# A change to a kernel

A Trainium2 kernel in raw Bass. Each change is traced through the code before it is run; then its result is given, and at the end why.

## The inputs

From the reference program:

~~~python
kernel_name = 'mk_flamingo_gated_d4_seqx_r8_73b3b2'
~~~

The reference program's inputs, by name, type and shape:

~~~text
x: float32 [8, 128, 512]
ctx_4096: float32 [8, 128, 512]
mask_Bx1x4096_ff1: float32 [8, 1, 512]
g_xattn: float32 [4]
g_ffn: float32 [4]
L0_xattn_Wq: float32 [64, 128]
L0_xattn_bq: float32 [64]
L0_xattn_Wk: float32 [64, 128]
L0_xattn_bk: float32 [64]
L0_xattn_Wv: float32 [64, 128]
L0_xattn_bv: float32 [64]
L0_xattn_Wo: float32 [128, 64]
L0_xattn_bo: float32 [128]
L0_ffn_w1: float32 [1376, 512]
L0_ffn_w2: float32 [1376, 512]
L0_ffn_w3: float32 [512, 1376]
L1_ffn_W_org: float32 [512, 512]
L1_ffn_lora_down: float32 [8, 512, 64]
L1_ffn_lora_up: float32 [8, 64, 512]
L1_ffn_lora_keys: float32 [8, 128]
L1_ffn_Wq: float32 [128, 512]
L2_xattn_Wq: float32 [1536, 512]
L2_xattn_Wk: float32 [384, 512]
L2_xattn_Wv: float32 [384, 512]
L2_xattn_Wo: float32 [512, 1536]
L2_ffn_W_base: float32 [512, 512]
L2_ffn_b_base: float32 [512]
L2_ffn_W_router: float32 [8, 512]
L2_ffn_A: float32 [8, 16, 512]
L2_ffn_B: float32 [8, 512, 16]
L3_xattn_wq: float32 [512, 512]
L3_xattn_wk: float32 [128, 512]
L3_xattn_wv: float32 [128, 512]
L3_xattn_wo: float32 [512, 512]
L3_xattn_ln_w: float32 [512]
L3_ffn_w_gate: float32 [1376, 512]
L3_ffn_w_up: float32 [1376, 512]
L3_ffn_w_down: float32 [512, 1376]
~~~

## The kernel

This version passes the check below. Parts that the changes do not touch are left out, as marked.

~~~python
from contextlib import ExitStack
import numpy as np
import concourse.bass as bass
from concourse import mybir
F32 = mybir.dt.float32
F16 = mybir.dt.float16
BF16 = mybir.dt.bfloat16
U32 = mybir.dt.uint32
ALU = mybir.AluOpType
ACT = mybir.ActivationFunctionType
AX = mybir.AxisListType
P = 128
NB = 8
# ... lines 14 to 16 left out
def after(eng, sem, value):
    eng.wait_ge(sem, value)
    if not isinstance(value, int):
        eng.sem_inc(PASSED[str(eng.engine)], 1)
PASSED = {}
class Chip:
    def __init__(self, nc, ctx, args, out):
# ... lines 24 to 32 left out
        self.ident16 = sb("ident16", [P, P], BF16)
# ... lines 34 to 51 left out
    def sb(self, name, shape, dt=F32, ctx=None):
        return (ctx or self.ctx).enter_context(self.nc.sbuf_tensor(name, shape, dt))
    def sem(self, name, ctx=None):
        if ctx is None:
            return self.ctx.enter_context(self.nc.semaphore(name))
# ... lines 57 to 64 left out
        self.s_l1f = self.sem("l1_ffn_weights_landed")
        self.s_l2a = self.sem("l2_attention_weights_landed")
        self.s_l2f = self.sem("l2_ffn_weights_landed")
        self.s_l3a = self.sem("l3_attention_weights_landed")
    def x_at(self, b):
        return self.x[:, bass.ds(b, 1), :].rearrange("p a n -> p (a n)")
# ... lines 71 to 76 stand in the diff
    stats, mv, rstd = chip.ln_stats, chip.ln_mv, chip.ln_rstd
    h_n = chip.hall[:, :].rearrange("p (b n) -> p b n", b=NB)
    h_t = chip.hall[:, :].rearrange("p (k t) -> p k t", k=KT)
    with ExitStack() as ctx:
        if transposed:
            hn = scratch if scratch is not None else chip.sb("ln_h" + tag, [P, 2, D], F32, ctx)
            ps = ctx.enter_context(nc.psum_tensor("ln_ps" + tag, [P, 2, D], F32))
        with nc.Block() as block:
# ... lines 85 to 90 left out
            def _(dve):
# ... lines 92 to 108 left out
                if not transposed:
                    with dve.Fori(0, NB) as b:
# ... lines 111 to 117 left out
                with dve.Fori(1, NB // 2) as pair:
# ... lines 119 to 129 left out
                if rms:
                    pool.wait_ge(sem["meanvar_ready"], base["meanvar_ready"] + NB + 3)
                    nc.gpsimd.tensor_tensor(chip.ln_rms[:], mv[:, :, 1], chip.ln_mhalf[:], ALU.pow)\
                      .then_inc(sem["rstd_ready"], 1)
                if prepare:
                    prepare(pool)
# ... lines 136 to 141 stand in the diff
                            mm = nc.tensor.transpose(ps[:, u, k * P:(k + 1) * P], hn[:, u, k * P:(k + 1) * P],
                                                     chip.ident[:])
                        mm.then_inc(sem["transposed"], 1)
                    with pe.Fori(1, NB // 2) as pair:
                        for u in range(2):
                            b = pair * 2 + u
                            after(pe, sem["h_ready"], b + (base["h_ready"] + 1))
                            after(pe, sem["stored"], b + (base["stored"] - 1))
                            for k in range(KT):
                                mm = nc.tensor.transpose(ps[:, u, k * P:(k + 1) * P], hn[:, u, k * P:(k + 1) * P],
# ... lines 152 to 154 left out
                def _(act):
                    with act.Fori(0, NB // 2) as pair:
                        for u in range(2):
                            b = pair * 2 + u
                            after(act, sem["transposed"], b + (base["transposed"] + 1))
                            nc.scalar.copy(h_t[:, :, bass.ds(b * P, P)],
                                           ps[:, u, :].rearrange("p (k t) -> p k t", k=KT))\
# ... lines 162 to 171 left out
    def __init__(self, chip, sem, name="next"):
        self.chip, self.base = chip, chip.ln_counts["stats_ready"]
# ... lines 174 to 191 left out
        chip = self.chip
# ... lines 193 to 196 left out
        chip = self.chip
# ... lines 198 to 200 left out
def load_inputs(chip, loads, constants, zeroed, s_zero):
    nc, a = chip.nc, chip.args
    with ExitStack() as ctx:
        ones = chip.sb("ones_f", [P, P], F32, ctx)
        with nc.Block() as block:
# ... lines 206 to 216 left out
            def _(pool):
# ... lines 218 to 220 left out
                for m in (chip.ident, chip.ident16):
# ... lines 222 to 229 left out
            def _(dve):
# ... lines 231 to 233 left out
                with dve.Fori(0, NB) as b:
# ... lines 235 to 239 left out
def l0_attention(chip):
    nc, a = chip.nc, chip.args
    h_n = chip.hall[:, :].rearrange("p (b n) -> p b n", b=NB)
    with ExitStack() as ctx:
# ... lines 244 to 299 left out
        s_x = sem("x_updated")
# ... lines 301 to 330 left out
        with ExitStack() as pctx:
            ps = lambda n, s, d=F32: pctx.enter_context(nc.psum_tensor("a0_" + n, s, d))
            pproj = ps("proj", [P, 2, D])
            psa = ps("sa", [P, 2, D])
            pst = ps("st", [P, 2, D])
            pmix = ps("mix", [P, D])
            po = ps("o", [P, D])
            with nc.Block() as block:
                @block.tensor
                def _(pe):
# ... lines 341 to 358 left out
                    def scores(b, s, m):
# ... lines 360 to 366 left out
                        for e in banks:
                            one = slice(rows[e].start, rows[e].start + 1)
                            nc.tensor.matmul(psa[:, e, :], ones16[one, :], mrow[one, s, :], start=True, stop=False,
                                             skip_group_check=True)
                        for n in range(WN):
                            c = slice(n * P, (n + 1) * P)
                            for e in banks:
                                mm = nc.tensor.matmul(psa[:, e, c], qk[rows[e], s, t, c], qk[rows[e], s, 2 + t, c],
                                                      start=False, stop=True, skip_group_check=True)
# ... lines 376 to 380 left out
                    def scores_t(b, s, m):
# ... lines 382 to 387 left out
                        for n in range(WN):
                            c = slice(n * P, (n + 1) * P)
                            for e in banks:
                                nc.tensor.matmul(pst[:, e, c], qk[rows[e], s, 2 + t, c], qk[rows[e], s, t, c],
                                                 start=(n == 0), stop=False, skip_group_check=True)
                            for e in banks:
                                one = slice(rows[e].start, rows[e].start + 1)
                                nc.tensor.matmul(pst[:, e, c], mrow[one, s, c], ones16[one, :],
                                                 start=False, stop=False, skip_group_check=True)
                            for e in banks:
                                mm = nc.tensor.matmul(pst[:, e, c], sel8[rows[e], 4 * t + n, :], nmt[rows[e], :],
                                                      start=False, stop=True, skip_group_check=True)
                        mm.then_inc(s_st, 1)
                    def pv(b, s, k):
# ... lines 402 to 404 left out
                        for n in range(WN):
                            c = slice(n * P, (n + 1) * P)
                            mm = nc.tensor.matmul(po[:, c], vpad[:, s, n, k * P:(k + 1) * P], pt[:, k % 4, c],
                                                  start=(k == 0 and n == 0), stop=(k == H0 - 1),
                                                  skip_group_check=True)
# ... lines 410 to 417 left out
                    def step(b, s, last=False):
                        n = b + 1
                        if not last:
                            proj(n, 0)
                            proj(n, 1)
                        scores_t(b, s, 0)
                        if not last:
                            proj(n, 2)
                        scores_t(b, s, 1)
                        pv(b, s, 0)
                        if not last:
                            proj(n, 3)
                        pv(b, s, 1)
                        scores_t(b, s, 2)
                        if not last:
                            v_proj(n)
                            scores(n, 1 - s, 0)
                        pv(b, s, 2)
                        pv(b, s, 3)
                        scores_t(b, s, 3)
                        if not last:
                            scores(n, 1 - s, 1)
                        pv(b, s, 4)
                        pv(b, s, 5)
                        if not last:
                            scores(n, 1 - s, 2)
                        pv(b, s, 6)
                        if not last:
                            scores(n, 1 - s, 3)
                        pv(b, s, 7)
                        if not last:
                            maxima_as_rows(n)
                    first(0, 0)
                    with pe.Fori(0, NB // 2 - 1) as pair:
# ... lines 452 to 456 left out
                def _(act):
# ... lines 458 to 474 left out
                    def step(b, last=False):
                        if not last:
                            biased(b + 1, 0)
                            static_ctx(b + 1)
                            biased(b + 1, 1)
                        for k in range(H0):
                            exponentials(b, k)
                            if k in (1, 3) and not last:
                                biased(b + 1, 2 + k // 2)
                        after(act, s_pv, b * 8 + 8)
                        after(act, s_o, b + 1)
                        nc.scalar.copy(oraw[:, :], po[:, :]).then_inc(s_or, 1)
# ... lines 487 to 490 left out
                    with act.Fori(0, NB - 1) as b:
# ... lines 492 to 495 left out
                def _(dve):
# ... lines 497 to 539 left out
                    with dve.Fori(0, NB // 2 - 1) as pair:
# ... lines 541 to 546 left out
            with nc.Block() as block:
                @block.scalar
                def _(act):
                    with act.Fori(0, NB // 2) as pair:
# ... lines 551 to 556 left out
                def _(pe):
                    pe.sem_inc(s_y, 2)
                    with pe.Fori(0, NB // 2) as pair:
                        for u in range(2):
                            b = pair * 2 + u
                            after(pe, s_gel, b + 1)
                            after(pe, s_x, b + 1)
# ... lines 564 to 566 left out
                def _(dve):
                    dve.sem_inc(s_x, 2)
                    with dve.Fori(0, NB // 2) as pair:
                        for u in range(2):
# ... lines 571 to 576 left out
                            nc.vector.scalar_tensor_tensor(out=chip.x_at(b), in0=tmp[:, u, :],
                                                           scalar=chip.tanh_g[:, 0:1], in1=chip.x_at(b),
                                                           op0=ALU.mult, op1=ALU.add).then_inc(s_x, 1)
                            row_stats(chip, dve, b, s_x, b + 3)
# ... lines 581 to 600 left out
def l0_ffn(chip):
# ... lines 602 to 614 left out
    with ExitStack() as ctx:
        sb = lambda n, s, d=F32: chip.sb("f0_" + n, s, d, ctx)
        sem = lambda n: chip.sem("f0_" + n, ctx)
        ps = lambda n, s, d=F32: ctx.enter_context(nc.psum_tensor("f0_" + n, s, d))
# ... lines 619 to 646 left out
        s_x = sem("x_updated")
# ... lines 648 to 658 left out
        first_norm = NextNorm(chip, sem, "first")
# ... lines 660 to 663 left out
        psum, pt = ps("sum", [P, 3, D]), ps("tr", [P, D])
        pg, pu = ps("gate", [P, 2, D]), ps("up", [P, 2, D])
        rows = lambda m: MLAST if isinstance(m, int) and m == MT - 1 else P
        blocks = lambda t: t.rearrange("p (g e) -> p g e", e=64)
        per_block = lambda t, n: t.rearrange("p (g a) -> p g a", a=1).broadcast_to([P, n, 64])
        with nc.Block() as block:
            @block.sync
            def _(sp):
                for dst, src, landed in first_loads:
                    sp.dma_start(dst, src).then_inc(landed, 16)
                with sp.Fori(1, MT // 2) as i:
# ... lines 675 to 697 left out
            def _(pe):
# ... lines 699 to 708 left out
                def level(m, k, first=False):
# ... lines 710 to 715 left out
                    for j in range(3):
                        mm = nc.tensor.matmul(psum[:, j, :], diag[:, k, :], side[:, k % RING, j * D:(j + 1) * D],
                                              start=(k == 0), stop=(k == LEVELS - 1), skip_group_check=True)
# ... lines 719 to 728 left out
                def gemm(m, u, idx):
# ... lines 730 to 733 left out
                    mm = nc.tensor.matmul((pg, pu)[w][0:r, g, :], wt[:, u, w, k, 0:r], h_t[:, k, g * D:(g + 1) * D],
                                          start=(k == 0), stop=(k == KT - 1), skip_group_check=True)
                    if k == KT - 1:
                        mm.then_inc(s_u if w else s_g, 1)
                def step(m, u):
                    for k in range(LEVELS):
                        level(m + 1, k)
                        if k % 3 == 2:
                            gemm(m, u, k // 3)
                    for idx in (5, 6, 7):
                        gemm(m, u, idx)
                    transposed(m + 1, 0)
                    for idx in (8, 9, 10):
                        gemm(m, u, idx)
                    transposed(m + 1, 1)
                    for idx in range(11, 16):
                        gemm(m, u, idx)
# ... lines 751 to 771 left out
                with pe.Fori(0, (MT - 3) // 2) as i:
# ... lines 773 to 780 left out
                for i in range(NB):
                    if i in (0, NB // 2):
                        pe.wait_ge(s_h, 2 * MT + 1 + i // (NB // 2))
                    if i >= 2:
                        pe.wait_ge(s_x, i - 1)
# ... lines 786 to 791 left out
            def _(act):
# ... lines 793 to 798 left out
                def w3_scaled(m, u):
                    after(act, s_used, m * LEVELS + (LEVELS + RING))
                    after(act, s_ams, m + 1)
                    for g in range((LAST3 if isinstance(m, int) and m == MT - 1 else D) // 64):
                        to = q3[:, bass.ds(m * D + 64 * g, 64)] if not isinstance(m, int) else \
# ... lines 804 to 814 left out
                def step(m, u):
                    silu(m, 0)
                    w3_scaled(m + 1, 1 - u)
                    stored(m + 1, 1 - u, 0)
                    stored(m + 1, 1 - u, 1)
                    silu(m, 1)
# ... lines 821 to 833 left out
                with act.Fori(0, (MT - 3) // 2) as i:
# ... lines 835 to 843 left out
            def _(dve):
# ... lines 845 to 874 left out
                def product(m, g):
# ... lines 876 to 878 left out
                    out = hid[0:r, m, g * D:(g + 1) * D] if isinstance(m, int) else \
                        hid[0:r, bass.ds(m, 1), g * D:(g + 1) * D].rearrange("p a n -> p (a n)")
                    nc.vector.tensor_tensor(out, pu[0:r, g, :], sil[0:r, g, :], ALU.mult).then_inc(s_h, 1)
                def step(m, u, landed, more=True):
                    sides(m + 1, 1 - u, range(0, 5))
                    if not (isinstance(m, int) and m == 0):
                        product(m - 1, 1)
                    sides(m + 1, 1 - u, range(5, LEVELS))
                    if more:
                        maxima(m + 2, u, landed)
                    scaled(m + 1, 1 - u)
                    if more:
                        normalized(m + 2, u)
                    product(m, 0)
# ... lines 893 to 909 left out
                with dve.Fori(0, (MT - 3) // 2) as i:
# ... lines 911 to 916 left out
                for b in range(NB):
                    dve.wait_ge(s_d, b + 1)
                    nc.vector.scalar_tensor_tensor(out=chip.x_at(b), in0=psum[:, b % 2, :], scalar=chip.tanh_g[:, 4:5],
                                                   in1=chip.x_at(b), op0=ALU.mult, op1=ALU.add).then_inc(s_x, 1)
                    row_stats(chip, dve, b, s_x, b + 1)
# ... lines 922 to 963 left out
def l1_attention(chip):
# ... lines 965 to 967 left out
    with ExitStack() as ctx:
        sb = lambda n, s, d=F32: chip.sb("a1_" + n, s, d, ctx)
        sem = lambda n: chip.sem("a1_" + n, ctx)
        ps = lambda n, s, d=F32: ctx.enter_context(nc.psum_tensor("a1_" + n, s, d))
        ptr, pout = ps("ps_tr", [P, 2, D]), ps("ps_out", [P, 2, KT, D // 2])
        pkv, py = ps("ps_kv", [P, 4, P]), ps("ps_y", [P, D])
# ... lines 974 to 997 left out
        s_x = sem("x_updated")
        with nc.Block() as block:
# ... lines 1000 to 1014 left out
            def _(act):
                with act.Fori(0, NB // 2) as pair:
# ... lines 1017 to 1021 left out
                                             ACT.Exp, bias=nmx[:, bass.ds(b, 1)], accum_out=ksum[:, bass.ds(b, 1)])\
                          .then_inc(s_ek, 1)
                    for u in range(2):
                        b = pair * 2 + u
                        after(act, s_out, b + 1)
                        nc.scalar.activation(eq[:, u, :], h_n[:, bass.ds(b, 1), :].rearrange("p a n -> p (a n)"),
# ... lines 1028 to 1033 stand in the diff
                def keys_transposed(pair):
                    for u in range(2):
                        after(pe, s_ek, pair * 2 + (u + 1))
                        for k in range(KT):
                            mm = nc.tensor.transpose(ptr[:, u, k * P:(k + 1) * P], ek[:, u, k * P:(k + 1) * P],
                                                     chip.ident[:])
# ... lines 1040 to 1057 left out
                def transposed_back(pair):
                    for u in range(2):
                        b = pair * 2 + u
                        after(pe, s_t, b + 1)
                        after(pe, s_x, b + 1)
                        for k in range(KT):
                            mm = nc.tensor.transpose(py[:, k * P:(k + 1) * P], tmp[:, u, k * P:(k + 1) * P],
# ... lines 1065 to 1067 left out
                with pe.Fori(0, NB // 2 - 1) as pair:
# ... lines 1069 to 1076 left out
            def _(dve):
                dve.sem_inc(s_x, 1)
# ... lines 1079 to 1097 left out
                def normalized(pair):
                    for u in range(2):
# ... lines 1100 to 1103 left out
                        nc.vector.tensor_tensor(tmp[:, u, :].rearrange("p (k g e) -> p k g e", k=KT, g=H1),
                                                pout[:, u, :, 0:P].rearrange("p k (g e) -> p k g e", g=H1),
                                                drec[:, u, :, :].rearrange("p k (g a) -> p k g a", a=1)
                                                .broadcast_to([P, KT, H1, C1]), ALU.mult).then_inc(s_t, 1)
                def updated(pair):
                    for u in range(2):
                        b = pair * 2 + u
                        after(dve, s_y, b + 1)
                        nc.vector.scalar_tensor_tensor(out=chip.x_at(b), in0=py[:, :], scalar=chip.tanh_g[:, 1:2],
                                                       in1=chip.x_at(b), op0=ALU.mult, op1=ALU.add).then_inc(s_x, 1)
                        row_stats(chip, dve, b, s_x, b + 2)
                def step(pair, further, more=True):
                    key_values(pair)
                    if further:
                        maxima(pair + 2)
                    if more:
                        keys_stored(pair + 1)
                    normalized(pair)
                    updated(pair)
# ... lines 1123 to 1130 left out
                with dve.Fori(0, NB // 2 - 2) as pair:
# ... lines 1132 to 1135 left out
def l1_ffn(chip):
# ... lines 1137 to 1141 left out
    with ExitStack() as ctx:
        sb = lambda n, s, d=F32: chip.sb("f1_" + n, s, d, ctx)
        sem = lambda n: chip.sem("f1_" + n, ctx)
        ps = lambda n, s, d=F32: ctx.enter_context(nc.psum_tensor("f1_" + n, s, d))
        norm = NextNorm(chip, sem)
        psc, phl, pout = ps("ps_score", [P, D]), ps("ps_hl", [P, KT, D]), ps("ps_out", [P, 2, D])
        ptn = ps("ps_norm", [P, D])
# ... lines 1149 to 1175 left out
        s_x = sem("x_updated")
        per_batch = lambda t, n: t[:, :].rearrange("p (b a) -> p b a", a=1).broadcast_to([t.shape[0], NB, n])
        with nc.Block() as block:
# ... lines 1179 to 1184 left out
            def _(pe):
# ... lines 1186 to 1204 left out
                def outputs(b):
                    if b >= 2:
                        pe.wait_ge(s_x, b - 1)
# ... lines 1208 to 1243 left out
            def _(dve):
# ... lines 1245 to 1248 left out
                nc.vector.scalar_tensor_tensor(out=qk[:, :, :], in0=pq.rearrange("p (b a) -> p b a", a=1)
                                               .broadcast_to([P, NB, E1]), scalar=1.0 / P / float(P) ** 0.5,
                                               in1=keys.rearrange("p (a e) -> p a e", a=1).broadcast_to([P, NB, E1]),
# ... lines 1252 to 1262 left out
                for half in range(2):
                    r = slice(64 * half, 64 * half + 64)
                    nc.vector.tensor_tensor(cc[r, :, :], e8[r, :, :].rearrange("p b (t h) -> p b t h", h=2)[:, :, :, half],
                                            er[r, :].rearrange("p (b a) -> p b a", a=1).broadcast_to([64, NB, KT]),
                                            ALU.mult).then_inc(s_cc, 1)
                dve.wait_ge(s_cc, 2)
                def scaled(b):
# ... lines 1270 to 1272 left out
                    nc.vector.tensor_tensor(hl[:, b % HALF, :, :], phl[:, :, (b % HALF) * P:(b % HALF + 1) * P],
                                            cc[:, b, :].rearrange("p (t a) -> p t a", a=1).broadcast_to([P, KT, P]),
                                            ALU.mult).then_inc(s_hl, 1)
                def updated(b):
                    dve.wait_ge(s_y, b + 1)
                    nc.vector.scalar_tensor_tensor(out=chip.x_at(b), in0=pout[:, b % 2, :], scalar=chip.tanh_g[:, 5:6],
                                                   in1=chip.x_at(b), op0=ALU.mult, op1=ALU.add).then_inc(s_x, 1)
                    row_stats(chip, dve, b, s_x, b + 1)
# ... lines 1281 to 1297 left out
class MxRounder:
    def __init__(self, nc, width, buf, sem, in_place=False):
        self.nc, nb = nc, width // MXB
        self.am, self.mlow = buf("largest_power", nb, F32), buf("least_m", nb, F32)
        self.lim, self.nlim = buf("limit", nb, BF16), buf("minus_limit", nb, BF16)
        self.ex = buf("exponents", width, F32)
        self.ma = self.ex if in_place else buf("m", width, F32)
        if not in_place:
            self.t1 = buf("shifted", width, F32)
            self.t2 = buf("rounded", width, BF16)
# ... lines 1308 to 1312 left out
    def per_block(self, t, r, c):
        return t[0:r, 0:c // MXB].rearrange("p (g a) -> p g a", a=1).broadcast_to([r, c // MXB, MXB])
# ... lines 1315 to 1317 left out
    def scales(self, dve, count, r, c, mbits):
# ... lines 1319 to 1321 left out
        after(dve, self.s_ex, count + 1)
        nc.vector.tensor_reduce(am, self.ex[0:r, 0:c].rearrange("p (g e) -> p g e", e=MXB), AX.X, ALU.max)\
          .then_inc(self.s_am, 1)
        after(dve, self.s_am, count + 1)
# ... lines 1326 to 1329 left out
    def magic(self, dve, count, r, c, mbits):
        blk = lambda t: t[0:r, 0:c].rearrange("p (g e) -> p g e", e=MXB)
        after(dve, self.s_sc, count * 3 + 3)
# ... lines 1333 to 1335 left out
    def shift(self, dve, count, src, r, c, t1=None, t2=None):
# ... lines 1337 to 1339 left out
        after(dve, self.s_ma, count + 1)
        nc.vector.tensor_tensor(t1, src, ma, ALU.add).then_inc(self.s_t1, 1)
        after(dve, self.s_t1, count * 3 + 1)
        nc.vector.tensor_tensor(t2, t1, ma, ALU.subtract).then_inc(self.s_t1, 1)
    def clip(self, dve, count, out, r, c, s_done, t2=None):
# ... lines 1345 to 1347 left out
        after(dve, self.s_t1, count * 3 + 2)
        nc.vector.tensor_tensor(t2, t2, self.per_block(self.lim, r, c), ALU.min).then_inc(self.s_t1, 1)
        after(dve, self.s_t1, count * 3 + 3)
        nc.vector.tensor_tensor(blk(out), t2, self.per_block(self.nlim, r, c), ALU.max).then_inc(s_done, 1)
    def whole(self, dve, count, src, out, r, c, mbits, s_done):
        self.powers(dve, src, r, c)
        self.scales(dve, count, r, c, mbits)
        self.magic(dve, count, r, c, mbits)
        self.shift(dve, count, src, r, c)
        self.clip(dve, count, out, r, c, s_done)
# ... lines 1358 to 1361 left out
def l2_attention(chip):
# ... lines 1363 to 1369 left out
    with ExitStack() as ctx:
# ... lines 1371 to 1389 left out
        def place(name, width, dt):
            at = 1 if width == WDC else 0
            region, start = spare[at]
            words = -(-width // (2 if dt == BF16 else 1))
            spare[at] = (region, start + words)
            buf = region[:, start:start + words]
            return buf.bitcast(BF16)[:, 0:width] if dt == BF16 else buf
# ... lines 1397 to 1421 left out
        s_x = sem("x_updated")
# ... lines 1423 to 1426 left out
        ps = lambda n, s, d=F32: ctx.enter_context(nc.psum_tensor("a2_ps_" + n, s, d))
        pst, pb, po, py = ps("st", [P, KV2, D]), ps("b", [P, 2, D]), ps("o", [P, D]), ps("y", [P, D])
# ... lines 1429 to 1431 left out
        with nc.Block() as block:
            @block.sync
            def _(sp):
# ... lines 1435 to 1448 left out
                with sp.Fori(1, NB) as j:
# ... lines 1450 to 1456 left out
            def _(pe):
# ... lines 1458 to 1475 left out
                def values(b, part, free=None):
# ... lines 1477 to 1479 left out
                    for k in range(KT):
                        mm = nc.tensor.matmul(py[:, 0:KV2 * HD2], (cs, hs)[part][:, k, :], wv[:, k, :],
                                              start=(k == 0), stop=(k == KT - 1))
                    mm.then_inc(s_vp, 1)
                def scores(b, pair, free=None):
# ... lines 1485 to 1490 left out
                    for e in range(2):
                        g = 2 * pair + e
                        for u in range(U):
                            for r in range(KV2):
                                mm = nc.tensor.matmul(pst[:, r, e * 2 * P:(e + 1) * 2 * P],
                                                      q16[row(r), u, g * P:(g + 1) * P], k16[row(r), u, :],
                                                      start=(u == 0), stop=(u == U - 1), skip_group_check=True)
# ... lines 1498 to 1503 left out
                def scores_t(b, part):
                    if part == 0:
                        after(pe, s_nmb, b + 1)
                    for u in range(U):
                        for r in range(KV2):
                            if part == 1 and u == 0:
                                after(pe, s_pt, b * 8 + (r + 1))
                            nc.tensor.matmul(pst[:, r, :], kt[row(r), u, part * P:(part + 1) * P], qt[row(r), u, :],
                                             start=(u == 0), stop=False, skip_group_check=True)
                    for r in range(KV2):
                        nc.tensor.matmul(pst[:, r, :], ones16[row(r), :],
                                         nmb[row(r), :, :].rearrange("p g t -> p (g t)"), start=False, stop=True,
                                         skip_group_check=True).then_inc(s_st, 1)
                def weighted_values(b, first=False):
# ... lines 1518 to 1521 left out
                    for out, of in [(po, lambda part, r: ones32[:, :])] + \
                            [(pst[:, u, :], lambda part, r, u=u: v[:, part, r, 32 * u:32 * u + 32]) for u in range(U)]:
                        for part, p in enumerate((pt0, pt1)):
                            for r in range(KV2):
                                mm = nc.tensor.matmul(out[row(r), :], of(part, r), p[:, r, :], start=(part == 0),
                                                      stop=(part == 1), skip_group_check=True)
# ... lines 1528 to 1614 left out
            def _(dve):
# ... lines 1616 to 1619 left out
                def updated(b):
                    after(dve, s_y, b + 1)
                    nc.vector.scalar_tensor_tensor(out=chip.x_at(b), in0=py[:, :], scalar=chip.tanh_g[:, 2:3],
                                                   in1=chip.x_at(b), op0=ALU.mult, op1=ALU.add).then_inc(s_x, 1)
# ... lines 1624 to 1630 left out
                def values(b, part):
                    after(dve, s_vp, b * 2 + (part + 1))
                    nc.vector.tensor_copy(v[:, part, :, :],
                                          py[:, 0:KV2 * HD2].rearrange("p (g e) -> p g e", g=KV2)).then_inc(s_v, 1)
# ... lines 1635 to 1666 left out
                def rounding(j, p, parts):
                    r, c = (P, WDC) if p == 3 else (GU[p][1], D)
                    src, count = raw[p % 2][0:r, 0:c], j * 4 + p
# ... lines 1670 to 1719 left out
def l2_ffn(chip):
    nc = chip.nc
    h_t = chip.hall[:, :].rearrange("p (k t) -> p k t", k=KT)
    with ExitStack() as ctx:
# ... lines 1724 to 1734 left out
        ps = lambda n, s, d=F32: ctx.enter_context(nc.psum_tensor("f2_ps_" + n, s, d))
# ... lines 1736 to 1762 left out
        s_x = sem("x_updated")
        with nc.Block() as block:
# ... lines 1765 to 1808 left out
            def _(dve):
                dve.sem_inc(s_x, 2)
# ... lines 1811 to 1816 left out
                with dve.Fori(0, NB // 2) as pair:
# ... lines 1818 to 1850 left out
                    for u in range(2):
# ... lines 1852 to 1854 left out
                        nc.vector.scalar_tensor_tensor(out=chip.x_at(b), in0=pout[:, u, :], scalar=chip.tanh_g[:, 6:7],
                                                       in1=chip.x_at(b), op0=ALU.mult, op1=ALU.add).then_inc(s_x, 1)
# ... lines 1857 to 1894 left out
    step = chip.regB[:, 0:NB * 3 * D // 2].bitcast(BF16).rearrange("p (j c n) -> p j c n", j=NB, c=3)
    return step[:, :, 0, :]
class RoundedInput:
    def __init__(self, chip, sb, sem):
        self.chip = chip
# ... lines 1900 to 1912 left out
    def meanvar(self, dve, b, count, x_updated):
        nc, chip = self.chip.nc, self.chip
        after(dve, *x_updated)
        nc.vector.bn_stats(self.stats[:, :], chip.x_at(b)).then_inc(self.s_mv, 1)
        after(dve, self.s_mv, count * 3 + 1)
        nc.vector.bn_aggr(self.mv[:, :], self.stats[:, :]).then_inc(self.s_mv, 1)
        after(dve, self.s_mv, count * 3 + 2)
        nc.vector.tensor_tensor(chip.ln_mv[:, bass.ds(b, 1), :].rearrange("p a n -> p (a n)"), self.mv[:, :],
                                self.eps[:, :], ALU.add).then_inc(self.s_mv, 1)
    def rstd(self, pool, b, count):
        chip = self.chip
        after(pool, self.s_mv, count * 3 + 3)
# ... lines 1925 to 1927 left out
    def begun(self, dve, b, count, rstd_here=True):
        chip, mx = self.chip, self.mx
        if rstd_here:
            after(dve, self.s_rstd, count + 1)
        chip.nc.vector.tensor_scalar(self.h[:, :], chip.x_at(b), chip.ln_mv[:, bass.ds(b, 1), 0],
                                     chip.ln_rstd[:, bass.ds(b, 1)], ALU.subtract, ALU.mult).then_inc(self.s_h, 1)
        after(dve, self.s_h, count + 1)
        mx.powers(dve, self.h[:, :], P, D)
        mx.scales(dve, count, P, D, 3)
        mx.magic(dve, count, P, D, 3)
        mx.shift(dve, count, self.h[:, :], P, D, t1=self.h[:, :], t2=self.of(b))
    def ended(self, dve, b, count):
        self.mx.clip(dve, count, self.of(b), P, D, self.s_xq, t2=self.of(b))
    def of(self, b):
        return self.out[:, bass.ds(b, 1), :].rearrange("p a n -> p (a n)")
def l3_attention(chip):
# ... lines 1944 to 1951 left out
    with ExitStack() as ctx:
# ... lines 1953 to 1997 left out
        s_x = sem("x_updated")
# ... lines 1999 to 2006 left out
        ps = lambda n, s, d=F32: ctx.enter_context(nc.psum_tensor("a3_ps_" + n, s, d))
        pa, pst = ps("a", [P, 2, D]), ps("st", [P, 2, D])
        po, pden = ps("o", [P, D]), ps("den", [P, D])
        pm, py = ps("mix", [P, D]), ps("y", [P, D])
        pk, pv_, pn = pm[:, 0:2 * P], pm[:, 2 * P:3 * P], pm[:, 3 * P:4 * P]
        with nc.Block() as block:
            @block.gpsimd
            def _(pool):
                rounded.constants(pool)
                with pool.Fori(0, NB) as b:
                    rounded.rstd(pool, b, b)
            @block.tensor
            def _(pe):
# ... lines 2020 to 2061 left out
                def scores_t(b, s, pair):
# ... lines 2063 to 2070 left out
                    for part in (qhi, qlo):
                        for n, c, r in units:
                            nc.tensor.matmul(pst[:, n % 2, :], k4[r, s, c * P:(c + 1) * P],
                                             part[r, s, c * QG * P:(c + 1) * QG * P], start=(part is qhi), stop=False,
                                             skip_group_check=True)
                    for n, c, r in units:
                        nc.tensor.matmul(pst[:, n % 2, :], sel2[r, c, :], nmb[r, :, :].rearrange("p i t -> p (i t)"),
                                         start=False, stop=True, skip_group_check=True).then_inc(s_st, 1)
                def weighted_values(b, s, half):
# ... lines 2080 to 2082 left out
                    for out, of in ((po, lambda g: v32[:, s, 32 * g:32 * g + 32]), (pden, lambda g: ones32[:, half, :])):
                        for j in range(4):
                            g = 2 * j + half
                            mm = nc.tensor.matmul(out[32 * j:32 * j + 32, :], of(g), pt[:, g, :], start=(half == 0),
                                                  stop=(half == 1), skip_group_check=True)
                    if half == 1:
                        mm.then_inc(s_pv, 1)
                def output(b, heads, after_weights=True):
# ... lines 2091 to 2094 left out
                    for i in heads:
                        mm = nc.tensor.matmul(py[:, :], ot[:, i * P:(i + 1) * P], wo[:, i, :], start=(i == 0),
# ... lines 2097 to 2099 left out
                pw = py[:, :].bitcast(BF16)
                def weights_transposed(j, f, first=False):
                    if f:
                        after(pe, s_ws, j * 4 + f)
                    elif not first:
                        after(pe, s_x, j)
                    piece = lambda r, p, at, c: rgu[0:r, bass.ds(j, 1), p, at:at + c].rearrange("p a n -> p (a n)")
                    if f < 2:
                        width = (232, 112)[f]
                        for p in ((0, 1), (2,))[f]:
                            at, r = GU[p]
                            at -= (0, 232)[f]
                            for k in range(KT):
                                mm = nc.tensor.transpose(pw[:, k * width + at:k * width + at + r],
                                                         piece(r, p, k * P, P), chip.ident16[0:r, 0:r])
                    else:
                        for m in ((0, 1, 2, 3, 4, 5), (6, 7, 8, 9, 10))[f - 2]:
# ... lines 2117 to 2119 left out
                            mm = nc.tensor.transpose(pw[0:r, to:to + P], rdown[:, bass.ds(j, 1), at:at + r]
                                                     .rearrange("p a n -> p (a n)"), chip.ident16[:])
                    mm.then_inc(s_tr, 1)
                def step(b, s, before=True, last=False):
                    n = b + 1
                    scores_t(b, s, 0)
                    if not last:
                        queries(n, range(0, 4))
                    weights_transposed(b, 0, first=not before)
                    scores_t(b, s, 1)
                    if not last:
                        queries(n, range(4, 8))
                    weights_transposed(b, 1)
                    if not last:
                        keys(n)
                    weights_transposed(b, 2)
                    scores_t(b, s, 2)
                    weights_transposed(b, 3)
                    if not last:
                        scores(n, 1 - s, 0)
                        values(n)
                    weighted_values(b, s, 0)
                    if not last:
                        scores(n, 1 - s, 1)
                    scores_t(b, s, 3)
                    if not last:
                        scores(n, 1 - s, 2)
                    if before:
                        output(b - 1, range(0, 2))
                    if not last:
                        scores(n, 1 - s, 3)
                    if before:
                        output(b - 1, range(2, 4))
                    if not last:
                        maxima_as_rows(n)
                    weighted_values(b, s, 1)
# ... lines 2156 to 2163 left out
                with pe.Fori(0, NB // 2 - 1) as pair:
# ... lines 2165 to 2169 left out
            def _(act):
                def context(b):
                    if not isinstance(b, int) or b:
# ... lines 2173 to 2187 left out
                def weights_stored(j, f):
                    after(act, s_tr, j * 4 + (f + 1))
                    if f < 2:
                        width = (232, 112)[f]
                        nc.scalar.copy(wgu[:, :, bass.ds(j * STEP_ROWS + 232 * f, width)],
                                       pw[:, 0:KT * width].rearrange("p (k h) -> p k h", k=KT)).then_inc(s_ws, 1)
# ... lines 2194 to 2203 left out
                def step(b, s, last=False):
                    if not last:
                        context(b + 1)
                    exponentials(b, 0)
                    exponentials(b, 1)
                    weights_stored(b, 0)
                    exponentials(b, 2)
                    exponentials(b, 3)
                    if not last:
                        queries(b + 1, 1 - s)
                    weights_stored(b, 1)
                    if not last:
                        keys(b + 1)
                    weights_stored(b, 2)
                    exponentials(b, 4)
                    exponentials(b, 5)
                    weights_stored(b, 3)
                    exponentials(b, 6)
                    exponentials(b, 7)
                pw = py[:, :].bitcast(BF16)
# ... lines 2224 to 2227 left out
                with act.Fori(0, NB // 2 - 1) as pair:
# ... lines 2229 to 2232 left out
            def _(dve):
                dve.sem_inc(s_o, 1)
                dve.sem_inc(s_k4, 1)
                dve.sem_inc(s_x, 1)
# ... lines 2237 to 2246 left out
                nc.vector.tensor_copy(sel2[:, :, :], sel2c[:, :].rearrange("p (c a) -> p c a", a=1)
                                      .broadcast_to([P, NC, P])).then_inc(s_k, 1)
                def updated(b):
                    after(dve, s_y, b + 1)
                    nc.vector.scalar_tensor_tensor(out=chip.x_at(b), in0=py[:, :], scalar=chip.tanh_g[:, 3:4],
                                                   in1=chip.x_at(b), op0=ALU.mult, op1=ALU.add).then_inc(s_x, 1)
                    rounded.meanvar(dve, b, b, (s_x, b + 2))
# ... lines 2254 to 2270 left out
                def maxima_spread(b):
                    after(dve, s_nt, b + 1)
                    nc.vector.tensor_tensor(nmb[:, :, :],
                                            pn.rearrange("p (a t) -> p a t", a=1).broadcast_to([P, QG, P]),
                                            head4[:, :].rearrange("p (i a) -> p i a", a=1).broadcast_to([P, QG, P]),
# ... lines 2276 to 2281 left out
                def step(b, s, before=True, rounds=True):
                    n = b + 1
                    if rounds:
                        rounded.begun(dve, b - 2, b - 2)
                    front(n, 1 - s)
                    maxima(n, 0)
                    values(n, 1 - s)
                    for unit in range(1, 4):
                        maxima(n, unit)
                    maxima_spread(n)
                    if before:
                        updated(b - 1)
                    back(b)
                    if rounds:
                        rounded.ended(dve, b - 2, b - 2)
# ... lines 2297 to 2305 left out
                with dve.Fori(1, NB // 2 - 1) as pair:
# ... lines 2307 to 2316 left out
def l3_ffn(chip):
# ... lines 2318 to 2320 left out
    with ExitStack() as ctx:
        sb = lambda n, s, d=F32: chip.sb("f3_" + n, s, d, ctx)
        sem = lambda n: chip.sem("f3_" + n, ctx)
        ps = lambda n, s, d=F32: ctx.enter_context(nc.psum_tensor("f3_ps_" + n, s, d))
# ... lines 2325 to 2332 left out
        ptr = ps("tr", [P, 2 * D], BF16)
        pg, pu, pd = ps("gate", [P, 3, D]), ps("up", [P, 3, D]), ps("down", [P, D])
# ... lines 2335 to 2339 left out
        s_hid = sem("hidden_ready")
# ... lines 2341 to 2344 left out
        s_x = sem("x_updated")
        with nc.Block() as block:
            @block.sync
            def _(sp):
                with sp.Fori(0, NB) as b:
                    after(sp, s_x, b + 1)
# ... lines 2351 to 2353 left out
            @block.tensor
            def _(pe):
                def x_transposed(b, first=False):
                    if not first:
                        after(pe, s_ht, b * 3 + 1)
                    for k in range(KT):
# ... lines 2360 to 2365 stand in the diff
                        if not first:
                            after(pe, s_hid, b * 3 + (n - 2))
                        for k in range(KT):
                            mm = nc.tensor.matmul(pg[:, n, 0:c], xt[:, k, :], wg[:, k, at:at + c],
                                                  start=(k == 0), stop=(k == KT - 1))
                        mm.then_inc(s_g, 1)
                        for k in range(KT):
                            mm = nc.tensor.matmul(pu[:, n, 0:c], xt[:, k, :], wu[:, k, at:at + c],
# ... lines 2374 to 2382 stand in the diff
                            mm = nc.tensor.transpose(ptr[0:r, (m % 8) * P:(m % 8 + 1) * P],
# ... lines 2384 to 2389 stand in the diff
                        mm = nc.tensor.matmul(pd[:, :], ht[0:r, m, :], wd[0:r, m, :], start=(m == 0), stop=(m == MT - 1))
                    mm.then_inc(s_y, 1)
                def step(b):
                    x_transposed(b + 1)
                    gate_and_up(b + 1)
                    hidden_transposed(b)
                    down(b)
# ... lines 2397 to 2403 stand in the diff
                hidden_transposed(NB - 1)
                down(NB - 1)
            @block.scalar
            def _(act):
                def x_stored(b):
                    after(act, s_xp, b + 1)
# ... lines 2410 to 2423 left out
                with act.Fori(0, NB - 1) as b:
# ... lines 2425 to 2429 left out
            def _(dve):
                def products(b):
                    for n, (at, c) in enumerate(CH):
                        after(dve, s_u, b * 3 + (n + 1))
                        after(dve, s_sil, b * 3 + (n + 1))
                        nc.vector.tensor_tensor(hid[:, at:at + c], pu[:, n, 0:c], sil[:, n, 0:c], ALU.mult)\
                          .then_inc(s_hid, 1)
                def updated(b):
                    after(dve, s_y, b + 1)
                    nc.vector.scalar_tensor_tensor(out=chip.x_at(b), in0=pd[:, :], scalar=chip.tanh_g[:, 7:8],
                                                   in1=chip.x_at(b), op0=ALU.mult, op1=ALU.add).then_inc(s_x, 1)
                def step(b, before=True):
                    products(b)
                    after(dve, s_hid, b * 3 + 3)
                    mh.powers(dve, hid[:, :], P, HF)
                    mh.scales(dve, b, P, HF, 3)
                    mh.magic(dve, b, P, HF, 3)
                    if before:
                        updated(b - 1)
                    mh.shift(dve, b, hid[:, :], P, HF)
                    mh.clip(dve, b, hq[:, :], P, HF, s_hq)
# ... lines 2451 to 2453 left out
                with dve.Fori(1, NB) as b:
# ... lines 2455 to 2459 left out
        chip = Chip(nc, ctx, args, out)
# ... lines 2461 to 2463 left out
def laid_out(i):
# ... lines 2465 to 2470 left out
    def heads4(w):
        w = w.reshape(2, 4, 1, 8, -1)
        return np.broadcast_to(w, (2, 4, 4, 8, w.shape[-1])).reshape(2, P, -1)
    def k_tiles(w):
        return c(w.T.reshape(-1, P, w.shape[0]).transpose(1, 0, 2))
# ... lines 2476 to 2500 left out
def kernel(**inputs):
# ... lines 2502 to 2505 left out
    for name, value in laid_out(inputs).items():
        arrays["in_" + name] = value
        args[name] = nc.dram_tensor("in_" + name, value.shape, mybir.dt.from_np(value.dtype),
# ... lines 2509 to 2513 left out
~~~

## The check

Each version is built for the chip and then run in the instruction-level simulator with its race detector on. The run must end, and the outputs must be finite and agree with the reference within bounds. A version can fail by a data race, a semaphore race, a deadlock, NaN or inf, wrong values, a read of memory that it has not written, or a refusal by the build. The simulator fills memory that was never written with NaN and refuses most reads of bytes that still belong to an earlier tile.

## Change 1, to the kernel above

~~~diff
--- before.py
+++ after.py
@@ -71,6 +71,12 @@
 def row_stats(chip, dve, b, s_x, updates):
     after(dve, s_x, updates)
     chip.nc.vector.bn_stats(chip.ln_stats[:, bass.ds(b, 1), :], chip.x_at(b)).then_inc(chip.ln_sems["stats_ready"], 1)
+def kept_busy(chip, out, count):
+    width = out.shape[-1]
+    moving = chip.ident16[:, :].rearrange("p (a n) -> p a n", a=1).broadcast_to([P, width // P, P])
+    for _ in range(count):
+        chip.nc.tensor.matmul(out.rearrange("p (a n) -> p a n", n=P), chip.ident16[:, :], moving, start=True, stop=True,
+                              skip_group_check=True)
 def layernorm_all(chip, tag, transposed, loads=None, rms=False, prepare=None, scratch=None):
     nc = chip.nc
     sem, base = chip.ln_sems, dict(chip.ln_counts)
@@ -136,6 +142,7 @@
             if transposed:
                 @block.tensor
                 def _(pe):
+                    kept_busy(chip, ps[:, 1, :], 12)
                     for u in range(2):
                         pe.wait_ge(sem["h_ready"], base["h_ready"] + u + 1)
                         for k in range(KT):
@@ -1028,6 +1035,7 @@
                                              ACT.Exp).then_inc(s_eq, 1)
             @block.tensor
             def _(pe):
+                kept_busy(chip, py[:, :], 20)
                 pe.wait_ge(s_c, 3)
                 pe.sem_inc(s_tr, 2)
                 pe.sem_inc(s_out, 2)
@@ -2360,6 +2368,9 @@
                         mm = nc.tensor.transpose(ptr[:, k * P:(k + 1) * P], rounded.of(b)[:, k * P:(k + 1) * P],
                                                  chip.ident16[:])
                     mm.then_inc(s_xp, 1)
+                    if not first:
+                        after(pe, s_hid, b * 3)
+                        kept_busy(chip, pu[:, 2, 0:P], 8)
                     after(pe, s_xt, b + 1)
                 def gate_and_up(b, first=False):
                     for n, (at, c) in enumerate(CH):
@@ -2374,9 +2385,13 @@
                                                   start=(k == 0), stop=(k == KT - 1))
                         mm.then_inc(s_u, 1)
                 def hidden_transposed(b):
+                    if not isinstance(b, int) or b:
+                        after(pe, s_x, b)
+                    kept_busy(chip, pd[:, 0:P], 16)
                     after(pe, s_hq, b + 1)
                     for half in range(2):
                         if half:
+                            kept_busy(chip, pd[:, 0:P], 12)
                             after(pe, s_ht, b * 3 + 5)
                         for m in range(8 * half, min(8 * half + 8, MT)):
                             r = P if m < MT - 1 else MLAST
@@ -2384,6 +2399,7 @@
                                                      hq[:, m * P:m * P + r], chip.ident16[:])
                         mm.then_inc(s_hp, 1)
                 def down(b):
+                    kept_busy(chip, pd[:, 0:P], 8)
                     after(pe, s_ht, b * 3 + 7)
                     for m in range(MT):
                         r = P if m < MT - 1 else MLAST
@@ -2397,7 +2413,8 @@
                 pe.sem_inc(s_ht, 4)
                 x_transposed(0, first=True)
                 gate_and_up(0, first=True)
-                with pe.Fori(0, NB - 2) as b:
+                step(0)
+                with pe.Fori(1, NB - 2) as b:
                     step(b)
                 pe.wait_ge(rounded.s_xq, 1)
                 step(NB - 2)
~~~

### Trace

1. The diff, in order.
   - A new helper `kept_busy(chip, out, count)` issues `count` bf16 matmuls. They read `chip.ident16` as stationary and as a broadcast moving operand, write `out` in PSUM with `start=True, stop=True`, and increment nothing.
   - `layernorm_all`, transposed form: 12 such matmuls into `ps[:, 1, :]` before the first `h_ready` wait.
   - `l1_attention`: 20 into `py[:, :]` before the `s_c` wait.
   - `l3_ffn`, `x_transposed`: when not first, a wait on `s_hid` for `b * 3`, then 8 matmuls into `pu[:, 2, 0:P]`, placed after `mm.then_inc(s_xp, 1)`.
   - `hidden_transposed`: a wait on `s_x` for `b` when b is not the integer 0, 16 matmuls into `pd[:, 0:P]`, and 12 more before the second half.
   - `down`: 8 into `pd[:, 0:P]` before the `s_ht` wait.
   - The loop: `step(0)` is peeled and the loop becomes `pe.Fori(1, NB - 2)`.

2. Operands of the helper. `ident16` is [128, 128] BF16 in SBUF. The view with a=1 is [128, 1, 128], broadcast to [128, width // 128, 128]. For `ps[:, 1, :]` and `py` the width is 512, so the moving operand is [128, 4, 128] and the output view is [128, 4, 128]. That is 512 fp32, exactly one 2 KiB bank. For `0:P` slices both are [128, 1, 128]. The moving limit of 512 is met, the output is F32 PSUM, and both inputs are bf16. No operand is out of bounds or in the wrong memory.

3. Who writes `ident16`? `load_inputs` has `for m in (chip.ident, chip.ident16):` on the pool queue inside its own `nc.Block()`. The buffer is a member of `Chip`, never scoped to a phase. The uses sit in later blocks. The body of the pool loop and the call order are left out, but layernorm reads `chip.ident` under the same name from the same loop, so both matrices become ready in that one block. The content is a finite identity.

4. Layernorm: can anyone read `ps[:, 1, :]` while the fillers write? The ACT copy waits `sem["transposed"]` for `b + (base["transposed"] + 1)`. Those increments come only from `mm.then_inc` on the real transposes, later in the PE queue. The Trainium skill's page on TensorE says MATMULs start and complete in program order, so for b=1 the fillers have landed before the transposes overwrite all 512 columns of bank 1. For b=0 the ACT reads bank 0 while PE may be in bank 1; that is a different bank. By the time the b=0 increment fires, all 12 fillers are complete. Does the transpose inherit a filler value? A transpose result replaces the slot, as it already must over each earlier pair's values. Closed.

5. `l1_attention`. `py` is declared separately from `ptr`, `pout` and `pkv`. Its printed readers and writers are `transposed_back` on PE and `updated` on DVE, the latter after `s_y >= b + 1`. The fillers are first in the block's PE stream, before `pe.sem_inc(s_tr, 2)`. They wait on nothing, so they only delay those increments. The real writers of `py` follow on PE in order, and no reader can pass `s_y` first. No fault here.

6. `pu[:, 2, 0:P]`: has DVE finished reading bank 2? `products(b)` reads `pu[:, n, 0:c]` and increments `s_hid` once per n. No initial increment of `s_hid` fits the existing wait `b * 3 + (n - 2)`: at b=1, n=0 it asks for 1, the first product of batch 0. After batch 0 the count is 3, after batch 1 it is 6, after batch 6 it is 21. In `step(0)`, `x_transposed(1)` waits 3: products 0, 1 and 2 of batch 0 are done. In `step(3)` it waits 12: batches 0 to 3. In `step(6)` it waits 21. In each case the last read of `pu[:, 2]` has completed. SiLU reads are in left-out lines, but `s_hid` also follows `s_sil`.

7. Can that earlier wait block progress? Before it, PE has already issued `s_xp` for batch b+1, so ACT's `x_stored(b + 1)` can run. `products(b)` needs `s_u` and `s_sil` of batch b, whose matmuls were issued by `gate_and_up(b)` in the previous step. On DVE, `products(b)` stands behind `step(b - 1)`, which contains `updated(b - 2)` needing `s_y` of b-1, given by `down(b - 2)`, two PE steps back. For b=1, `products(1)` follows DVE `step(0, before=False)`. The original gate at n=2 already asked for the same value `(b + 1) * 3` before any `hidden_transposed(b)`. The ACT order is left out; a cycle would need the SiLU of batch b to stand behind something that PE gives only after gate work on b+1. Nothing printed suggests it. Closed as far as printed.

8. `pd` in `hidden_transposed`. The reader is `updated(b)`: `in0=pd[:, :]`, then `s_x` +1. The SP loop stores batch b at `s_x >= b + 1`, so the count has no offset. At b=0 there is no earlier reader. At b=1 the wait is 1, `updated(0)` done. At b=5 it is 5; at b=6, integer 6; at b=7, integer 7, `updated(6)`. So each filler into bank `pd` comes after the last read of it.

9. Does the `s_x` wait close a cycle? `updated(b - 1)` sits in DVE `step(b)` before `shift` and `clip`, and needs `s_y >= b`, given by `down(b - 1)` in the previous PE step. The following PE wait `s_hq >= b + 1` comes from `clip`, later on the same DVE queue. The new wait is therefore implied by the old one and cannot hang. Only `updated` is printed as incrementing `s_x`, on one queue, so no second increment can meet the wait.

10. Remaining fillers. The 12 between halves and the 8 in `down(b)` write `pd` after the `s_x` wait of the same b, and the next DVE read of `pd` requires `s_y >= b + 1`, after `down(b)`. Does filler data leak into the sum? The first real matmul has `start=(m == 0)`, which clears the bits and overwrites all 512 columns. `pu[:, 2]` likewise restarts at k=0. `then_inc` in `hidden_transposed` and `down` attaches to `mm`, which the helper does not rebind.

11. Peeling. Before: 0..5, then 6, then the tail for 7. After: 0, then 1..5, then 6, then the tail. Batches are unchanged. `step(0)` passes integers to `bass.ds`, as `x_transposed(0)` does already. `after` then omits the `PASSED` increment; its declaration is left out, and no printed line waits on it. Inside the loop b is at least 1, so the unconditional `s_x` wait is right.

12. Weighing. The riskiest new access is the filler into `pd[:, 0:P]` while DVE may still read it in `updated(b - 1)`; `after(pe, s_x, b)` closes it. The `pu` filler is closed by `after(pe, s_hid, b * 3)`. No fault was found; what is left is the unseen ACT order and the builder. The forecast is a pass.

Verdict before the run: it passes the check (chance of passing: 88 in 100).

### Result

The version passed the check. It also gave the right result on a Trainium2 chip.

## Why change 1 passed

A near version failed with a data race:

~~~text
PsumBankConflict: PSUM bank conflict (core 0): DVE READ(f3_ps_up) and the earlier PE WRITE(f3_ps_up) both use PSUM bank 6, partitions 0-31, and nothing orders them: the earlier instruction is PE instruction #5680 and engine DVE is only synchronized with PE instructions through #5668.
Prior Instruction I-8949 :  PE Matmult out=[dt.float32@f3_ps_up_set+1376:[[1536, 128], [1, 128]]] in=[dt.bfloat16@ident16_set:[[128, 128], [1, 128]], dt.bfloat16@ident16_set:[[128, 128], [1, 128]]] start_tensor_calc=True stop_tensor_calc=True tile_size=(128, 128) tile_position=(0, 0) 
[cut]
~~~

From that version to this one:

~~~diff
--- before.py
+++ after.py
@@ -2369,5 +2369,7 @@
                                                  chip.ident16[:])
                     mm.then_inc(s_xp, 1)
-                    kept_busy(chip, pu[:, 2, 352:480], 8)
+                    if not first:
+                        after(pe, s_hid, b * 3)
+                        kept_busy(chip, pu[:, 2, 0:P], 8)
                     after(pe, s_xt, b + 1)
                 def gate_and_up(b, first=False):
@@ -2384,9 +2386,11 @@
                         mm.then_inc(s_u, 1)
                 def hidden_transposed(b):
-                    kept_busy(chip, pu[:, 2, 352:480], 16)
+                    if not isinstance(b, int) or b:
+                        after(pe, s_x, b)
+                    kept_busy(chip, pd[:, 0:P], 16)
                     after(pe, s_hq, b + 1)
                     for half in range(2):
                         if half:
-                            kept_busy(chip, pu[:, 2, 352:480], 12)
+                            kept_busy(chip, pd[:, 0:P], 12)
                             after(pe, s_ht, b * 3 + 5)
                         for m in range(8 * half, min(8 * half + 8, MT)):
@@ -2396,5 +2400,5 @@
                         mm.then_inc(s_hp, 1)
                 def down(b):
-                    kept_busy(chip, pu[:, 2, 352:480], 8)
+                    kept_busy(chip, pd[:, 0:P], 8)
                     after(pe, s_ht, b * 3 + 7)
                     for m in range(MT):
@@ -2410,5 +2414,6 @@
                 x_transposed(0, first=True)
                 gate_and_up(0, first=True)
-                with pe.Fori(0, NB - 2) as b:
+                step(0)
+                with pe.Fori(1, NB - 2) as b:
                     step(b)
                 pe.wait_ge(rounded.s_xq, 1)
~~~

The riskiest spot is the filler in `x_transposed`. It writes `pu[:, 2, 0:P]` after `gate_and_up` has released that bank to DVE, whose `products` reads `pu[:, n, 0:c]`. `after(pe, s_hid, b * 3)` keeps it right. In `step(0)` it waits for 3, so all three products of batch 0 have finished; in `step(6)` it waits for 21.

The near version put every l3 filler into `pu[:, 2, 352:480]` with no wait. Its write at `f3_ps_up_set+1376` is element 2*512+352, bank 2 of the tensor. The checker found PE #5680 unordered with a DVE read of the same bank, with DVE synchronized only through #5668. If waits are not counted, the gap of 12 fits the last of the 8 fillers after the 4 transposes in `x_transposed(1)`, which follows `gate_and_up(0)`. By the gap alone the twelfth of the 16 fillers in `hidden_transposed` would fit too, but in `step(0)` those come after `gate_and_up(1)`, whose wait for `s_hid` 3 already needs `products(0)` to have read `pu[:, 2]`. The repair orders the fillers in `x_transposed` and moves those in `hidden_transposed` out of `pu`.

Choosing other columns did not help. The message and the Trainium skill's page on PSUM both decide by bank and 32-partition quadrant, not by address.

The other l3 fillers now use `pd[:, 0:P]`. `after(pe, s_x, b)` places them after `updated(b - 1)` has read `pd`, and `updated(b)` cannot read before `down(b)` raises `s_y`. The real matmuls restart with `start=(m == 0)`, which overwrites filler values.

The trace in hindsight. The forecast was right. Steps 6 and 8 decided it, with the counts 3, 12 and 21 for `s_hid` and 1, 5, 6 and 7 for `s_x` all correct on recount; step 10 closed the leftover values.

Step 11 is false in part: of `PASSED` it says "its declaration is left out", yet `PASSED = {}` is printed; only the code that fills it is not.

Step 7 rested on the unprinted ACT order and on an unprinted `step(0, before=False)` call; the pass settles that no deadlock arose there in the runs. Step 3 rested on the unprinted loop body that fills `ident16`; the runs show no unwritten read.

To carry over. When dummy matmuls are added into a PSUM tensor already in use, look for a wait that puts them after the last DVE or ACT read of that whole bank and quadrant; writing columns that nobody reads does not separate the accesses.
